# A change to a kernel

A Trainium2 kernel in raw Bass. Each change is traced through the code before it is run; then its result is given, and at the end why.

## The inputs

From the reference program:

~~~python
kernel_name = 'mk_perceiver_d2_seqx_r8_5a59be'
~~~

The reference program's inputs, by name, type and shape:

~~~text
x: float32 [16, 64, 256]
ctx_512: float32 [16, 1601, 64]
L0_xattn_Wq: float32 [2048, 256]
L0_xattn_w_kc_q: float32 [16, 128, 192]
L0_xattn_w_kc_kv: float32 [16, 128, 64]
L0_xattn_W_qr: float32 [16, 192, 64]
L0_xattn_W_kr: float32 [16, 64, 64]
L0_xattn_Wo: float32 [256, 2048]
L0_attn_W_q: float32 [256, 256]
L0_attn_W_k: float32 [256, 256]
L0_attn_W_v: float32 [256, 256]
L0_attn_W_o: float32 [256, 256]
L0_ffn_gate_w: float32 [16, 256]
L0_ffn_w_gate: float32 [16, 256, 176]
L0_ffn_w_up: float32 [16, 256, 176]
L0_ffn_w_down: float32 [16, 176, 256]
L0_ffn_sw_gate: float32 [256, 352]
L0_ffn_sw_up: float32 [256, 352]
L0_ffn_sw_down: float32 [352, 256]
L1_xattn_Wq: float32 [256, 256]
L1_xattn_Wkv_expand: float32 [512, 64]
L1_xattn_Wout: float32 [256, 256]
L1_attn_ln_w: float32 [256]
L1_attn_ln_b: float32 [256]
L1_attn_Wk: float32 [256, 256]
L1_attn_Wv: float32 [256, 256]
L1_attn_Wr: float32 [256, 256]
L1_attn_Wo: float32 [256, 256]
L1_attn_mix_k: float32 [256]
L1_attn_mix_v: float32 [256]
L1_attn_mix_r: float32 [256]
L1_attn_time_decay: float32 [256]
L1_attn_current_token_weight: float32 [256]
L1_ffn_gate_w: float32 [64, 256]
L1_ffn_gu_w: float32 [64, 128, 256]
L1_ffn_dp_w: float32 [64, 256, 64]
L1_ffn_sh_gate_w: float32 [64, 256]
L1_ffn_sh_up_w: float32 [64, 256]
L1_ffn_sh_down_w: float32 [256, 64]
L1_ffn_sh_gate1_w: float32 [1, 256]
~~~

## The kernel

This version passes the check below. Parts that the changes do not touch are left out, as marked.

~~~python
from contextlib import ExitStack
import concourse.bass as bass
from concourse import mybir
F32 = mybir.dt.float32
F32R = mybir.dt.float32r
BF16 = mybir.dt.bfloat16
ALU = mybir.AluOpType
ACT = mybir.ActivationFunctionType
AX = mybir.AxisListType
P = 128
BATCH, SEQ, HID = 16, 64, 256
TOK = BATCH * SEQ
TILES = TOK // P
HC = HID // P
BLK = 512
EPS = 1e-5
NEG = -1.0e30
HEADS = 16
# ... lines 19 to 39 left out
    def link(ins):
        n[0] += 1
        ins.then_inc(sem, 1)
        eng.wait_ge(sem, n[0])
    return link
def layernorm(nc, sems, name, X, ident, outs, affine=None, s_affine=None, twice=False, loads=None, x_load=None):
    with ExitStack() as ctx:
# ... lines 47 to 52 left out
        psT = [ctx.enter_context(nc.psum_tensor(f"{name}_psT{i}", [P, BLK], F32)) for i in range(4)]
        s_dve, s_var, s_sd, s_xn, s_tr, s_hi, s_lo = (
            sem(n) for n in ("dve", "var", "sd", "xn", "tr", "hi", "lo"))
        with nc.Block() as block:
# ... lines 57 to 61 left out
            def _(dve):
                link = chain(dve, s_dve)
                def normalise(n, x, signal):
# ... lines 65 to 72 left out
                    dve.tensor_scalar(var[:, :], mv[:, :, 1], EPS, None, ALU.add).then_inc(s_var, 1)
                    dve.wait_ge(s_sd, n + 1)
                    link(dve.reciprocal(r0[:, :], sd[:, :]))
                    link(dve.tensor_tensor(t0[:, :], r0[:, :], r0[:, :], ALU.mult))
                    link(dve.tensor_tensor(t0[:, :], t0[:, :], var[:, :], ALU.mult))
                    link(dve.tensor_scalar(t0[:, :], t0[:, :], -0.5, 1.5, ALU.mult, ALU.add))
                    link(dve.tensor_tensor(rstd[:, :], r0[:, :], t0[:, :], ALU.mult))
                    for t in range(TILES):
                        last = dve.tensor_scalar(xn[:, t, :], x[:, t, :], mv[:, t, 0:1], rstd[:, t:t + 1],
                                                 ALU.subtract, ALU.mult)
# ... lines 83 to 85 left out
                if twice:
                    link(normalise(0, X, False))
                    link(dve.tensor_tensor(X[:, :, :], X[:, :, :], xn[:, :, :], ALU.add))
                    normalise(1, xn, True)
                else:
                    normalise(0, X, True)
                if affine is not None:
                    dve.wait_ge(s_affine, 16)
                for g in range(4):
                    c, half = g % 2, g // 2
                    cols = slice(half * BLK, half * BLK + BLK)
                    if len(outs) == 2:
                        dve.wait_ge(s_hi, g + 1)
                        dve.tensor_tensor(outs[1][:, c, cols], psT[g][:, :], outs[0][:, c, cols].bitcast(F32),
                                          ALU.subtract).then_inc(s_lo, 1)
                    elif g % 2:
                        dve.wait_ge(s_tr, g + 1)
                        if affine is None:
                            dve.tensor_copy(outs[0][:, c, cols], psT[g][:, :]).then_inc(s_lo, 1)
                        else:
                            w, b = affine
                            dve.tensor_scalar(outs[0][:, c, cols], psT[g][:, :], w[:, c:c + 1], b[:, c:c + 1],
                                              ALU.mult, ALU.add).then_inc(s_lo, 1)
            @block.tensor
            def _(pe):
                for g in range(4):
                    c, half = g % 2, g // 2
                    for j in range(4):
# ... lines 114 to 116 left out
                        last = pe.transpose(psT[g][:, j * P:(j + 1) * P], xn[:, t, c * P:(c + 1) * P], ident[:, :])
                    last.then_inc(s_tr, 1)
            @block.scalar
            def _(act):
# ... lines 121 to 125 left out
                for g in range(4):
                    c, half = g % 2, g // 2
                    cols = slice(half * BLK, half * BLK + BLK)
                    if len(outs) == 2:
                        act.wait_ge(s_tr, g + 1)
                        act.activation(outs[0][:, c, cols], psT[g][:, :], ACT.Copy).then_inc(s_hi, 1)
                    elif g % 2 == 0:
                        act.wait_ge(s_tr, g + 1)
                        if affine is None:
                            act.activation(outs[0][:, c, cols], psT[g][:, :], ACT.Copy).then_inc(s_hi, 1)
                        else:
                            w, b = affine
                            act.activation(outs[0][:, c, cols], psT[g][:, :], ACT.Identity,
# ... lines 139 to 143 left out
def make_rope(nc, sems, ctx, raw, s_raw, cosN, sinN, KV):
# ... lines 145 to 148 left out
    def piece(pool, b, bk, u):
# ... lines 150 to 155 left out
        pool.tensor_tensor(ta, raw[:, k0:k1, :], c, ALU.mult).then_inc(s_prod, 1)
        pool.tensor_tensor(tb[:, :, 0:H], raw[:, k0:k1, H:DC], s[:, :, 0:H], ALU.mult).then_inc(s_prod, 1)
        pool.tensor_tensor(tb[:, :, H:DC], raw[:, k0:k1, 0:H], s[:, :, H:DC], ALU.mult).then_inc(s_prod, 1)
        pool.wait_ge(s_prod, (b * 7 + u) * 3 + 3)
        pool.tensor_tensor(KV[bk % 4][:, k0:k1, :], ta, tb, ALU.add).then_inc(s_rope, 1)
# ... lines 161 to 256 left out
def latent_attention(nc, sems, X, xnT, ident, Md, V, src, raw, s_raw, KV, rope, s_rope):
    with ExitStack() as ctx:
        sb = lambda n, s, d=F32: ctx.enter_context(nc.sbuf_tensor("la_" + n, s, d))
        sem = lambda n: sems("la_" + n)
        ps = lambda n, w: ctx.enter_context(nc.psum_tensor("la_" + n, [P, w], F32))
# ... lines 262 to 274 left out
        psT = [ps(f"psT{i}", BLK) for i in range(3)]
        psV = [ps(f"psV{i}", BLK) for i in range(2)]
        psM = ps("psM", BLK)
        (s_sA, s_sB, s_mxA, s_mxB, s_m, s_mT, s_mrow, s_tp, s_ex, s_add, s_part, s_sum, s_sm,
         s_pv, s_rs, s_ctx, s_msc, s_mhi, s_mlo, s_zero) = (
            sem(n) for n in ("sA", "sB", "mxA", "mxB", "m", "mT", "mrow", "tp", "ex", "add", "part", "sum",
# ... lines 281 to 289 left out
        def place(kt):
            return kt if kt < 4 else 4 if kt == KT - 1 else kt + 2
# ... lines 292 to 300 left out
        def rows(kt):
            return KLAST if kt == KT - 1 else P
        def tiles(g):
            return range(2 * g, min(2 * g + 2, KT))
        def k_round(pe, slot, g):
            for j, kt in enumerate(range(8 * g, min(8 * g + 8, KT), 2)):
                n = rows(kt)
                last = pe.transpose(psM[:, j * P:j * P + n], KV[slot][0:n, kt:kt + 2, :].rearrange("p t d -> p (t d)"),
# ... lines 309 to 352 left out
        def exponents(pe, n, pt, g):
# ... lines 354 to 361 left out
            for j, kt in enumerate(tiles(g)):
                m = rows(kt)
                o = psT[g % 3][0:m, j * QP:(j + 1) * QP]
                pe.matmul(o, KThi[bb][:, kt * P:kt * P + m], queries(pt, 0, 4), start=True, stop=False)
                last = pe.matmul(o, KTlo[bb][:, kt * P:kt * P + m], Qm[pt % 2][:, :], start=False, stop=True)
            last.then_inc(s_tp, 1)
        def values(pe, quad, pt, kslot, kts):
# ... lines 369 to 372 left out
            for kt in kts:
                n = rows(kt)
                for k in range(2):
                    last = pe.matmul(psV[pt // 2 % 2][64 * k:64 * k + 64, 0:QP], KV[kslot][0:n, kt, :],
                                     PT[(pt + k) % 4][0:n, place(kt), :], start=(kt == 0), stop=(kt == KT - 1))
# ... lines 378 to 408 left out
        with nc.Block() as block:
# ... lines 410 to 419 left out
            def _(pool):
                def partial(n, pt):
# ... lines 422 to 425 left out
                    pool.tensor_tensor(part[:, :, :], p[:, 6:10, :], p[:, 10:14, :], ALU.add).then_inc(s_add, 1)
                    pool.wait_ge(s_add, 2 * n + 1)
                    pool.tensor_tensor(part[:, 0:2, :], part[:, 0:2, :], part[:, 2:4, :], ALU.add).then_inc(s_add, 1)
                    pool.wait_ge(s_add, 2 * n + 2)
                    pool.tensor_tensor(p[:, PARTIAL, :], part[:, 0, :], part[:, 1, :], ALU.add).then_inc(s_part, 1)
# ... lines 431 to 444 left out
            def _(pe):
# ... lines 446 to 459 left out
                def step(i, pt, last):
# ... lines 461 to 486 left out
                for pt in range(PB):
                    step(0, pt, False)
                with pe.Fori(1, TURNS - 1) as i:
                    for pt in range(PB):
                        step(i, pt, False)
                for pt in range(PB):
                    step(TURNS - 1, pt, True)
# ... lines 494 to 497 left out
            def _(act):
# ... lines 499 to 522 left out
                def exps(n, pt, quad, g):
# ... lines 524 to 529 left out
                    act.activation(PT[pt % 4][0:m, place(kts[0]):place(kts[0]) + len(kts), :].rearrange("p t q -> p (t q)"),
                                   psT[g % 3][0:m, 0:QP * len(kts)], ACT.Exp).then_inc(s_ex, 1)
# ... lines 532 to 556 left out
            def _(dve):
# ... lines 558 to 593 left out
                def maximum_a(n, k):
                    dve.wait_ge(s_sA, n * 2 + k + 1)
                    dve.tensor_reduce(nm[:, k, 0:1], psS[:, 0:KA], AX.X, ALU.max, negate=True).then_inc(s_mxA, 1)
                def maximum_b(n, k):
                    U = n * 2 + k
                    dve.wait_ge(s_sB, U + 1)
                    dve.tensor_reduce(nm[:, k, 1:2], psS[:, 0:KB], AX.X, ALU.max, negate=True).then_inc(s_mxB, 1)
# ... lines 601 to 604 left out
                def sum_tiles(n, pt, quad):
# ... lines 606 to 609 left out
                    dve.tensor_reduce(sums[pt % 2][:, :], PT[pt % 4][:, 0:6, :].rearrange("p t q -> p q t"),
                                      AX.X, ALU.add).then_inc(s_sum, 1)
                def quotient(quad, b, qq, half):
# ... lines 613 to 618 left out
                    dve.tensor_tensor(ctx_all[:, h:h + 2, bass.ds(b, 1), :].rearrange("p j b s -> p j (b s)"),
                                      psV[qq][:, q].rearrange("p (j s) -> p j s", j=2),
                                      rsum[:, q].rearrange("p (j s) -> p j s", j=2), ALU.mult).then_inc(s_ctx, 1)
# ... lines 622 to 625 left out
                def turn(i, last, steps):
                    for pt in steps:
# ... lines 628 to 649 left out
        s_o, s_x = sem("o"), sem("x")
        psO = [psS, psM]
        with nc.Block() as block:
            @block.tensor
            def _(pe):
                for t in range(TILES):
# ... lines 656 to 661 left out
                    last.then_inc(s_o, 1)
            @block.vector
            def _(dve):
                for t in range(TILES):
                    dve.wait_ge(s_o, t + 1)
                    dve.tensor_tensor(X[:, t, :], X[:, t, :], psO[t % 2][:, 0:HID], ALU.add).then_inc(s_x, 1)
def head_attention(nc, sems, name, X, qin, ident, wq, s_w, mask_value, keys, values, out_w):
    shared = values is None
    with ExitStack() as ctx:
        sb = lambda n, s, d=F32: ctx.enter_context(nc.sbuf_tensor(f"{name}_{n}", s, d))
        sem = lambda n: sems(f"{name}_{n}")
        ps = lambda n: ctx.enter_context(nc.psum_tensor(f"{name}_{n}", [P, BLK], F32))
# ... lines 674 to 685 left out
        E = [sb(f"E{i}", [P, HEADS, SEQ]) for i in range(2)]
        mx, sm, rs = (sb(n, [P, HEADS]) for n in ("mx", "sm", "rs"))
        if shared:
            v = sb("v", [P, TILES, HID])
            pbar = sb("pbar", [P, 2, SEQ])
            pbT = sb("pbT", [P, P])
            blockmask = sb("blockmask", [P, P])
# ... lines 693 to 700 left out
        psT = [ps("psT0"), ps("psT1")]
        s_pool, s_c2, s_z, s_p, s_pe, s_kb, s_kbp, s_s, s_dch, s_D, s_E, s_rs, s_En, s_free = (
            sem(n) for n in ("pool", "c2", "z", "p", "pe", "kb", "kbp", "s", "dch", "D", "E", "rs", "En", "free"))
        s_a, s_ae, s_b, s_be, s_o, s_oe, s_f, s_fe = (sem(n) for n in ("a", "ae", "b", "be", "o", "oe", "f", "fe"))
        s_D2 = sem("D2")
        NV = TILES if shared else BATCH // 2
        def steps(T):
            return [(k, T - k) for k in range(5) if 0 <= T - k < TILES]
        with nc.Block() as block:
            @block.gpsimd
            def _(pool):
# ... lines 712 to 714 left out
                if shared:
                    link(pool.memset(blockmask[:, :], 0.0))
                    for k in range(2):
                        link(pool.memset(blockmask[64 * k:64 * k + 64, 64 * k:64 * k + 64], 1.0))
# ... lines 719 to 729 left out
                for blk in range(2):
                    pool.wait_ge(s_pe, 4 + 2 * (blk + 1))
                    for b in range(8 * blk + 1, 8 * blk + 8, 2):
                        for c in range(HC):
                            last = pool.tensor_tensor(
                                kblk[:, c, b, :, :],
                                kT[:, c, b * SEQ:(b + 1) * SEQ].unsqueeze(1).broadcast_to([P, HPC, SEQ]),
                                headmask[:, :].unsqueeze(2).broadcast_to([P, HPC, SEQ]), ALU.mult)
                        last.then_inc(s_kbp, 1)
                for T in range(TILES):
                    pool.wait_ge(s_rs, T + 1)
                    e = E[T % 2]
                    pool.tensor_tensor(e[:, :, :], e[:, :, :], rs[:, :].unsqueeze(2).broadcast_to([P, HEADS, SEQ]),
                                       ALU.mult).then_inc(s_En, 1)
            @block.tensor
            def _(pe):
# ... lines 746 to 763 left out
                for g in range(NV):
                    o = bank()
                    if shared:
# ... lines 767 to 776 left out
                    n += 1
                pe.wait_ge(s_pe, n)
                pe.wait_ge(s_c2, 1)
                pe.wait_ge(s_z, 1 if shared else 2)
                def tail(k, T):
                    if k == 1 and shared:
                        pe.wait_ge(s_a, T + 1)
                        if T:
                            pe.wait_ge(s_ae, T)
                        pe.transpose(psT[0][:, 0:P], pbar[:, :, :].rearrange("p a k -> p (a k)"),
                                     ident[:, :]).then_inc(s_b, 1)
                    elif k == 1:
                        pe.wait_ge(s_En, T + 1)
                        for g in range(2):
                            if T:
                                pe.wait_ge(s_ae, 2 * T - 1 + g)
                            for j in range(4):
                                last = pe.transpose(psT[g][:, j * P:(j + 1) * P],
                                                    E[T % 2][:, 8 * g + 2 * j:8 * g + 2 * j + 2, :].rearrange(
                                                        "p h k -> p (h k)"), ident[:, :])
                            last.then_inc(s_b, 1)
                    elif k == 2 and shared:
                        pe.wait_ge(s_ae, T + 1)
                        if T:
                            pe.wait_ge(s_oe, T)
                        for c in range(HC):
                            last = pe.matmul(psT[1][:, c * P:(c + 1) * P], v[:, T, c * P:(c + 1) * P], pbT[:, :],
                                             start=True, stop=True)
                        last.then_inc(s_o, 1)
                    elif k == 2:
                        pe.wait_ge(s_ae, 2 * T + 2)
                        if T:
                            pe.wait_ge(s_o, T)
                        if T >= 2:
                            pe.wait_ge(s_fe, T - 1)
                        for p in range(PAIRS):
                            for bb in range(2):
                                last = pe.matmul(psP[0][64 * bb:64 * bb + 64, 32 * p:32 * p + 32],
                                                 AT[:, p, 64 * bb:64 * bb + 64],
                                                 vblk[:, 2 * T + bb, p, :, :].rearrange("p a d -> p (a d)"),
                                                 start=True, stop=True)
                        last.then_inc(s_be, 1)
                    elif k == 3 and not shared:
                        pe.wait_ge(s_o, T + 1)
                        if T:
                            pe.wait_ge(s_oe, T)
                        for c in range(HC):
                            last = pe.transpose(psP[1][:, c * P:(c + 1) * P], Os[:, c * P:(c + 1) * P], ident[:, :])
                        last.then_inc(s_D2, 1)
                        pe.wait_ge(s_oe, T + 1)
                        pe.wait_ge(s_o, min(T + 2, TILES))
                        if T:
                            pe.wait_ge(s_fe, T)
                        for c in range(HC):
                            last = pe.matmul(psP[0][:, HID:2 * HID], oT[:, c, :], out_w[:, c, :],
                                             start=(c == 0), stop=(c == HC - 1))
                        last.then_inc(s_f, 1)
                    elif k == 3:
                        pe.wait_ge(s_oe, T + 1)
                        if T:
                            pe.wait_ge(s_fe, T)
                        for c in range(HC):
                            last = pe.matmul(psP[0][:, 0:HID], oT[:, c, :], out_w[:, c, :],
                                             start=(c == 0), stop=(c == HC - 1))
                        last.then_inc(s_f, 1)
                def scores(T):
                    pe.wait_ge(s_kb, T + 1)
                    pe.wait_ge(s_kbp, T + 1)
                    if T >= 2:
                        pe.wait_ge(s_D, T - 1)
                    for c in range(HC):
                        for bb in range(2):
                            pe.matmul(psS[T % 2][c][64 * bb:64 * bb + 64, :], identb[:, 64 * bb:64 * bb + 64],
                                      causal[:, :, :].rearrange("p h k -> p (h k)"), start=True, stop=False)
                        for bb in range(2):
                            b = 2 * T + bb
                            last = pe.matmul(psS[T % 2][c][64 * bb:64 * bb + 64, :],
                                             qT[:, c, b * SEQ:(b + 1) * SEQ],
                                             kblk[:, c, b, :, :].rearrange("p h k -> p (h k)"),
                                             start=False, stop=True)
# ... lines 857 to 866 stand in the diff
                n = 0
                for dst in (qT, kT):
                    for blk in range(2):
                        for oc in range(HC):
                            act.wait_ge(s_p, n + 1)
                            act.activation(dst[:, oc, blk * BLK:(blk + 1) * BLK], psP[n % 2][:, :],
                                           ACT.Copy).then_inc(s_pe, 1)
                            n += 1
                if not shared:
                    act.wait_ge(s_z, 2)
                for g in range(NV):
                    act.wait_ge(s_p, n + 1)
                    if shared:
                        act.activation(v[:, g, :], psP[n % 2][:, 0:HID], ACT.Copy).then_inc(s_pe, 1)
                    else:
                        for half in range(2):
                            src_ = psP[n % 2][64 * half:64 * half + 64, :].rearrange(
                                "p (b j a d) -> p b j a d", b=2, j=PAIRS, a=2)
                            for bb in range(2):
                                last = act.activation(vblk[64 * half:64 * half + 64, 2 * g + bb, :, half, :],
                                                      src_[:, bb, :, half, :], ACT.Copy)
                        last.then_inc(s_pe, 1)
                    n += 1
                for step in range(TILES + 4):
                    for k, T in steps(step):
                        if k == 0:
                            act.wait_ge(s_D, T + 1)
                            if T >= 2:
                                if shared:
                                    act.wait_ge(s_a, T - 1)
                                else:
                                    act.wait_ge(s_b, 2 * T - 2)
                            act.activation(E[T % 2][:, :, :], D[T % 2][:, :, :], ACT.Exp, scale=scale).then_inc(s_E, 1)
                        elif k == 1 and not shared:
                            if T:
                                act.wait_ge(s_be, T)
                            for g in range(2):
                                act.wait_ge(s_b, 2 * T + g + 1)
                                act.activation(AT[:, 4 * g:4 * g + 4, :].rearrange("p j q -> p (j q)"), psT[g][:, :],
                                               ACT.Copy).then_inc(s_ae, 1)
                        elif k == 2 and shared:
                            act.wait_ge(s_o, T + 1)
                            if T:
                                act.wait_ge(s_f, T)
                            act.activation(oT[:, :, :].rearrange("p c t -> p (c t)"), psT[1][:, 0:HID],
                                           ACT.Copy).then_inc(s_oe, 1)
                        elif k == 2:
                            act.wait_ge(s_be, T + 1)
                            if T:
                                act.wait_ge(s_D2, T)
                            act.activation(Os[:, :], psP[0][:, 0:HID], ACT.Copy).then_inc(s_o, 1)
            @block.vector
            def _(dve):
                link = chain(dve, s_dch)
                dve.tensor_copy(identb[:, :], ident[:, :]).then_inc(s_z, 1)
                dve.wait_ge(s_c2, 1)
                for blk in range(2):
                    dve.wait_ge(s_pe, 4 + 2 * (blk + 1))
                    for b in range(8 * blk, 8 * blk + 8, 2):
                        for c in range(HC):
                            last = dve.tensor_tensor(
                                kblk[:, c, b, :, :],
                                kT[:, c, b * SEQ:(b + 1) * SEQ].unsqueeze(1).broadcast_to([P, HPC, SEQ]),
                                headmask[:, :].unsqueeze(2).broadcast_to([P, HPC, SEQ]), ALU.mult)
                        last.then_inc(s_kb, 1)
                for step in range(TILES + 4):
                    for k, T in steps(step):
                        if k == 0:
                            s3 = [psS[T % 2][c][:, :].rearrange("p (h k) -> p h k", h=HPC) for c in range(HC)]
                            dve.wait_ge(s_s, T + 1)
                            for c in range(HC):
                                last = dve.tensor_reduce(mx[:, c * HPC:(c + 1) * HPC], s3[c], AX.X, ALU.max)
                            link(last)
                            if T >= 2:
                                dve.wait_ge(s_E, T - 1)
                            for c in range(HC):
                                last = dve.tensor_tensor(D[T % 2][:, c * HPC:(c + 1) * HPC, :], s3[c],
# ... lines 944 to 965 stand in the diff
                                if T:
                                    dve.wait_ge(s_f, T)
                                dve.tensor_copy(oT[:, :, :].rearrange("p c t -> p (c t)"),
                                                psP[1][:, 0:HID]).then_inc(s_oe, 1)
# ... lines 970 to 981 stand in the diff
        sem = lambda n: sems(f"{name}_{n}")
        ps = lambda n: ctx.enter_context(nc.psum_tensor(f"{name}_{n}", [P, BLK], F32))
        EW = router.shape[-1]
        SW = 6 * P
        WW = SW + P
        Wraw = [sb(f"Wraw{i}", [P, WW]) for i in range(2)]
        Whi = [sb(f"Whi{i}", [P, WW], F32R) for i in range(2)]
        Wlo = [sb(f"Wlo{i}", [P, SW], F32R) for i in range(2)]
        rw = sb("rw", [P, HC, EW])
        rhi, rlo = sb("rhi", [P, HC, EW], F32R), sb("rlo", [P, HC, EW], F32R)
        L = sb("L", [P, TILES, EW])
        m8 = sb("m8", [P, TILES, 8])
        gt, eq, cum, rst, ex = (sb(n, [P, TILES, E]) for n in ("gt", "eq", "cum", "rst", "ex"))
        need, ssum, rsum, sg = (sb(n, [P, TILES]) for n in ("need", "ssum", "rsum", "sg"))
        cmb = [sb(f"cmb{i}", [P, TILES, P]) for i in range(2 if gated else 1)]
        cT = [sb(f"cT{i}", [P, TOK], F32R) for i in range(2 if gated else 1)]
        a = [sb(f"a{i}", [P, BLK]) for i in range(2)]
        t = sb("t", [P, BLK])
        h = [sb(f"h{i}", [P, BLK]) for i in range(2)]
        hhi = [sb(f"hhi{i}", [P, BLK], F32R) for i in range(2)]
        hlo = [sb(f"hlo{i}", [P, BLK], F32R) for i in range(2)]
        yT = sb("yT", [P, HC, TOK])
        acc = [[ps(f"acc{o}{b}") for b in range(2)] for o in range(HC)]
        psG = [ps("psG0"), ps("psG1")]
        psU, psC = ps("psU"), ps("psC")
        s_wr = [sem(f"wr{i}") for i in range(2)]
        (s_r, s_rs, s_l, s_le, s_dch, s_z, s_e, s_c, s_ct, s_cte, s_whi, s_wlo, s_g, s_u, s_cc, s_a, s_t, s_h, s_hhi,
         s_hlo, s_d, s_y, s_ye, s_yv, s_tr, s_x) = (
            sem(n) for n in ("r", "rs", "l", "le", "dch", "z", "e", "c", "ct", "cte", "whi", "wlo", "g", "u", "cc",
                             "a", "t", "h", "hhi", "hlo", "d", "y", "ye", "yv", "tr", "x"))
        NC = len(cT)
        LAST = NT - 1
        def tiles(eng, body):
            for j in range(3):
                body(j, j % 2)
            with eng.Fori(1, (NT - 3) // 2) as i:
                body(2 * i + 1, 1)
                body(2 * i + 2, 0)
            body(LAST - 1, 1)
            body(LAST, 0)
        with nc.Block() as block:
            @block.sync
            def _(sp):
                sp.dma_start(rw[:], router).then_inc(s_r, 16)
                def load(j, slot):
                    if not isinstance(j, int) or j >= 2:
                        sp.wait_ge(s_wlo, j - 1)
                    sp.dma_start(Wraw[slot][:, :], stream[j]).then_inc(s_wr[slot], 16)
                tiles(sp, load)
                if out is not None:
                    view = out.rearrange("(t p) h -> p t h", p=P)
                    for T in range(TILES):
                        sp.wait_ge(s_x, T + 1)
                        sp.dma_start(view[:, T, :], X[:, T, :]).then_inc(s_out, 16)
                    sp.wait_ge(s_out, 16 * TILES)
            @block.gpsimd
            def _(pool):
                pool.memset(rst[:, :, :], 1.0).then_inc(s_z, 1)
                for c in cmb:
                    pool.memset(c[:, :, :], 0.0).then_inc(s_z, 1)
                pool.wait_ge(s_z, 1 + NC)
                pool.memset(rst[:, :, 0:1], 0.0).then_inc(s_z, 1)
                if not gated:
                    pool.memset(cmb[0][:, :, E:E + 1], 1.0).then_inc(s_z, 1)
                def split_lo(j, slot):
                    pool.wait_ge(s_whi, j + 1)
                    pool.tensor_tensor(Wlo[slot][:, :], Wraw[slot][:, 0:SW], Whi[slot][:, 0:SW].bitcast(F32),
                                       ALU.subtract).then_inc(s_wlo, 1)
                def tile(j, slot):
                    for blk in range(2):
                        r = 2 * j + blk
                        pool.wait_ge(s_hhi, r + 1)
                        pool.tensor_tensor(hlo[blk][:, :], h[blk][:, :], hhi[blk][:, :].bitcast(F32),
                                           ALU.subtract).then_inc(s_hlo, 1)
                        if blk == 0 and not (isinstance(j, int) and j == LAST):
                            split_lo(j + 1, 1 - slot)
                split_lo(0, 0)
                tiles(pool, tile)
            @block.tensor
            def _(pe):
# ... lines 1062 to 1093 left out
                def tile(j, slot):
                    const = isinstance(j, int)
                    for blk in range(2):
# ... lines 1097 to 1100 left out
                        if not (const and r < 2):
                            pe.wait_ge(s_a, r - 1)
# ... lines 1103 to 1131 left out
            def _(act):
# ... lines 1133 to 1138 left out
                if gated:
                    act.activation(sg[:, :], L[:, :, E], ACT.Exp, scale=-1.0).then_inc(s_e, 1)
# ... lines 1141 to 1153 left out
                def tile(j, slot):
                    for blk in range(2):
# ... lines 1156 to 1159 left out
                        act.activation(a[blk][:, :], psG[blk][:, :], ACT.Silu).then_inc(s_a, 1)
# ... lines 1161 to 1172 left out
            def _(dve):
# ... lines 1174 to 1179 left out
                for T in range(TILES):
                    last = dve.max(m8[:, T, :], L[:, T, 0:E])
                link(last)
                wide = lambda col: col.broadcast_to([P, TILES, E])
                logits, kth = L[:, :, 0:E], m8[:, :, K - 1:K]
# ... lines 1185 to 1187 left out
                dve.tensor_reduce(need[:, :], gt[:, :, :], AX.X, ALU.add)
                flat = lambda x: x[:, :, :].rearrange("p t e -> p (t e)")
                link(dve.tensor_tensor_scan(flat(cum), flat(rst), flat(eq), 0.0, ALU.mult, ALU.add))
                link(dve.tensor_scalar(need[:, :], need[:, :], -1.0, float(K), ALU.mult, ALU.add))
                link(dve.tensor_tensor(cum[:, :, :], cum[:, :, :], need[:, :].unsqueeze(2).broadcast_to([P, TILES, E]),
                                       ALU.is_le))
                link(dve.tensor_tensor(eq[:, :, :], eq[:, :, :], cum[:, :, :], ALU.mult))
                link(dve.tensor_tensor(gt[:, :, :], gt[:, :, :], eq[:, :, :], ALU.add))
                dve.wait_ge(s_e, 3 if gated else 2)
                link(dve.tensor_tensor(ex[:, :, :], ex[:, :, :], gt[:, :, :], ALU.mult))
                link(dve.tensor_reduce(ssum[:, :], ex[:, :, :], AX.X, ALU.add))
                link(dve.reciprocal(rsum[:, :], ssum[:, :]))
                link(dve.tensor_tensor(ex[:, :, :], ex[:, :, :], rsum[:, :].unsqueeze(2).broadcast_to([P, TILES, E]),
                                       ALU.mult))
                lo0 = E if gated else E + 1
                link(dve.tensor_copy(cmb[0][:, :, 0:E].bitcast(F32R), ex[:, :, :]))
                last = dve.tensor_tensor(cmb[0][:, :, lo0:lo0 + E], ex[:, :, :], cmb[0][:, :, 0:E], ALU.subtract)
                if gated:
                    link(dve.tensor_scalar(sg[:, :], sg[:, :], 1.0, None, ALU.add))
# ... lines 1207 to 1210 left out
                def tile(j, slot):
                    for blk in range(2):
                        r = 2 * j + blk
                        dve.wait_ge(s_a, r + 1)
                        dve.wait_ge(s_u, r + 1)
                        dve.tensor_tensor(t[:, :], a[blk][:, :], psU[:, :], ALU.mult).then_inc(s_t, 1)
# ... lines 1217 to 1220 left out
                        dve.tensor_tensor(h[blk][:, :], t[:, :], psC[:, :], ALU.mult).then_inc(s_h, 1)
# ... lines 1222 to 1226 left out
                for T in range(TILES):
                    dve.wait_ge(s_tr, T + 1)
                    dve.tensor_tensor(X[:, T, :], X[:, T, :], banks[T % 4][:, 0:HID], ALU.add).then_inc(s_x, 1)
def time_mix(nc, sems, X, xT, w, cols, s_w):
    with ExitStack() as ctx:
# ... lines 1232 to 1245 left out
        s_dch, s_pch, s_mix, s_pr, s_ev, s_dy, s_np, s_arg, s_exp, s_ekv, s_p2, s_rw, s_o, s_x, s_z, s_den = (
# ... lines 1247 to 1250 left out
        before = lambda x, c: x[:, c, :].rearrange("p (b t) -> p b t", t=SEQ)[:, :, 0:SEQ - 1]
        with nc.Block() as block:
            @block.tensor
            def _(pe):
# ... lines 1255 to 1268 left out
                for T in range(TILES):
# ... lines 1270 to 1272 left out
                    last.then_inc(s_o, 1)
# ... lines 1274 to 1286 left out
            def _(pool):
# ... lines 1288 to 1291 left out
                for c in range(HC):
                    pool.wait_ge(s_exp, 4 * c + 2)
                    pool.tensor_tensor(dx[:, c, :], ek[:, c, :], v[:, c, :], ALU.mult).then_inc(s_ekv, 1)
                    pool.wait_ge(s_exp, 4 * c + 4)
                    pool.tensor_tensor(sx[:, c, :], ec[:, c, :], v[:, c, :], ALU.mult).then_inc(s_p2, 1)
                    pool.wait_ge(s_den, c + 1)
                    pool.tensor_tensor(normp[:, c, :], ep[:, c, :], den[:, c, 0:TOK], ALU.mult).then_inc(s_p2, 1)
            @block.vector
            def _(dve):
# ... lines 1301 to 1306 left out
                for m, mix in enumerate(("mix_k", "mix_v", "mix_r")):
                    for c in range(HC):
                        dve.scalar_tensor_tensor(mixed[m][:, c, :], dx[:, c, :], cols[mix][:, c:c + 1], sx[:, c, :],
                                                 ALU.mult, ALU.add).then_inc(s_mix, 1)
                dve.wait_ge(s_dy, 1)
                dve.wait_ge(s_z, 4)
                link(dve.tensor_scalar(decay[:, :], decay[:, :], -1.0, None, ALU.mult))
                for c in range(HC):
                    link(dve.tensor_scalar(dec[:, c, :], xT[:, c, :], 0.0, decay[:, c:c + 1], ALU.mult, ALU.add))
# ... lines 1316 to 1318 left out
                for c in range(HC):
                    link(dve.tensor_tensor_scan(norm[:, c, :], dec[:, c, :], k[:, c, :], NEG, ALU.add, ALU.max))
                    link(dve.tensor_copy(rest(normp, c), before(norm, c)))
                    dve.scalar_tensor_tensor(ed[:, c, :], normp[:, c, :], decay[:, c:c + 1], norm[:, c, :],
                                             ALU.add, ALU.subtract).then_inc(s_arg, 1)
                    dve.tensor_tensor(ek[:, c, :], k[:, c, :], norm[:, c, :], ALU.subtract).then_inc(s_arg, 1)
                    link(dve.scalar_tensor_tensor(cn[:, c, :], k[:, c, :], cw[:, c:c + 1], normp[:, c, :],
                                                  ALU.add, ALU.max))
                    dve.tensor_tensor(ep[:, c, :], normp[:, c, :], cn[:, c, :], ALU.subtract).then_inc(s_arg, 1)
                    dve.scalar_tensor_tensor(ec[:, c, :], k[:, c, :], cw[:, c:c + 1], cn[:, c, :],
                                             ALU.add, ALU.subtract).then_inc(s_arg, 1)
                for c in range(HC):
                    dve.wait_ge(s_exp, 4 * c + 2)
                    dve.tensor_tensor_scan(den[:, c, 1:TOK + 1], ed[:, c, :], ek[:, c, :], 0.0,
                                           ALU.mult, ALU.add).then_inc(s_den, 1)
                    dve.wait_ge(s_ekv, c + 1)
                    link(dve.tensor_tensor_scan(num[:, c, 1:TOK + 1], ed[:, c, :], dx[:, c, :], 0.0,
                                                ALU.mult, ALU.add))
                    dve.wait_ge(s_exp, 4 * c + 4)
                    link(dve.tensor_tensor(cn[:, c, :], ep[:, c, :], num[:, c, 0:TOK], ALU.mult))
                    dve.wait_ge(s_p2, 2 * c + 1)
                    link(dve.tensor_tensor(cn[:, c, :], cn[:, c, :], sx[:, c, :], ALU.add))
                    dve.wait_ge(s_p2, 2 * c + 2)
                    link(dve.tensor_tensor(dec[:, c, :], normp[:, c, :], ec[:, c, :], ALU.add))
                    link(dve.reciprocal(dec[:, c, :], dec[:, c, :]))
                    link(dve.tensor_tensor(cn[:, c, :], cn[:, c, :], dec[:, c, :], ALU.mult))
                    dve.wait_ge(s_ev, 12)
                    dve.tensor_tensor(rwkv[:, c, :], cn[:, c, :], r[:, c, :], ALU.mult).then_inc(s_rw, 1)
                for T in range(TILES):
                    dve.wait_ge(s_o, T + 1)
                    dve.tensor_tensor(X[:, T, :], X[:, T, :], bank[T][:, 0:HID], ALU.add).then_inc(s_x, 1)
def perceiver(nc, src, out, upto=99, start=0):
    with ExitStack() as top:
        sb = lambda n, s, d=F32: top.enter_context(nc.sbuf_tensor(n, s, d))
        sem = lambda n: nc.alloc_semaphore(n)
        sems = Semaphores(nc)
        X = sb("X", [P, TILES, HID])
# ... lines 1356 to 1359 left out
        if start:
            with nc.Block() as block:
# ... lines 1362 to 1368 left out
                def _(sp):
                    for k in range(2):
                        sp.dma_start(X[:, 4 * k:4 * k + 4, :], x_view[:, 4 * k:4 * k + 4, :]).then_inc(s_x[k], 16)
                    sp.wait_ge(s_x[0], 16)
                    sp.wait_ge(s_x[1], 16)
        if start == 0:
          with ExitStack() as ctx:
# ... lines 1376 to 1385 left out
            with ExitStack() as wctx:
                w = latent_weight_buffers(nc, wctx)
                s_w = {n: sems("w_" + n) for n in w}
                with nc.Block() as block:
# ... lines 1390 to 1399 left out
                    def _(sp):
                        for k in range(2):
                            sp.dma_start(X[:, 4 * k:4 * k + 4, :], x_view[:, 4 * k:4 * k + 4, :]).then_inc(s_x[k], 16)
# ... lines 1403 to 1411 left out
                layernorm(nc, sems, "ln0", X, ident, (xnT,), loads=loads, x_load=s_x)
                latent_weights(nc, sems, Md, V, w, s_w, src, raw, s_raw, rope, s_rope)
            latent_attention(nc, sems, X, xnT, ident, Md, V, src, raw, s_raw, KV, rope, s_rope)
            sems.recycle()
        if start <= 1 < upto:
          with ExitStack() as ctx:
# ... lines 1418 to 1424 left out
            layernorm(nc, sems, "ln1", X, ident, (xnT,), loads=loads)
            head_attention(nc, sems, "a0", X, xnT, ident, w["a0_wq"], list(s_w.values()), -1.0e9,
                           (w["a0_wk"], xnT, w["a0_wv"]), None, w["a0_wo"])
        if start <= 2 < upto:
          with ExitStack() as ctx:
            s3 = lambda n, s, d=F32: ctx.enter_context(nc.sbuf_tensor(n, s, d))
            xhi, xlo = s3("f0_xhi", [P, HC, TOK], F32R), s3("f0_xlo", [P, HC, TOK], F32R)
            layernorm(nc, sems, "ln2", X, ident, (xhi, xlo))
            experts(nc, sems, "f0", X, xhi, xlo, ident, src["f0_stream"], src["f0_router"], 16, 4, 25, False)
            sems.recycle()
        if start <= 3 < upto:
          with ExitStack() as ctx:
# ... lines 1437 to 1445 left out
            layernorm(nc, sems, "ln3", X, ident, (xnT,), loads=loads)
            head_attention(nc, sems, "x1", X, xnT, ident, w["x1_wq"], list(s_w.values()), NEG,
                           (w["x1_wk"], w["x1_lat"], w["x1_wv"]), "latent", w["x1_wo"])
        if start <= 4 < upto:
          with ExitStack() as ctx:
# ... lines 1451 to 1463 left out
            layernorm(nc, sems, "ln4", X, ident, (xT,), affine=(col["ln_w"], col["ln_b"]), s_affine=s_cols, twice=True,
                      loads=loads)
            time_mix(nc, sems, X, xT, w, col, s_w)
        if start <= 5 < upto:
          with ExitStack() as ctx:
            s6 = lambda n, s, d=F32: ctx.enter_context(nc.sbuf_tensor(n, s, d))
            xhi, xlo = s6("f1_xhi", [P, HC, TOK], F32R), s6("f1_xlo", [P, HC, TOK], F32R)
            layernorm(nc, sems, "ln5", X, ident, (xhi, xlo))
            experts(nc, sems, "f1", X, xhi, xlo, ident, src["f1_stream"], src["f1_router"], 64, 8, 33, True, out, s_out)
        else:
            with nc.Block() as block:
                @block.sync
                def _(sp):
                    sp.dma_start(out.rearrange("(t p) h -> p t h", p=P), X[:]).then_inc(s_out, 16)
# ... lines 1478 to 1506 left out
def layouts(a):
# ... lines 1508 to 1537 left out
    E, I, NT = 16, 176, 25
    flat = lambda w: w.transpose(1, 0, 2).reshape(HID, -1)
    owner = np.minimum(np.arange(NT * P) // I, E)
    sel = np.zeros((P, NT * P), np.float32)
    for half in range(2):
        sel[owner + (E + 1) * half, np.arange(NT * P)] = 1.0
    d["f0_stream"] = stream(np.concatenate([flat(a["L0_ffn_w_gate"]), a["L0_ffn_sw_gate"]], 1),
                            np.concatenate([flat(a["L0_ffn_w_up"]), a["L0_ffn_sw_up"]], 1),
                            np.concatenate([a["L0_ffn_w_down"].reshape(E * I, HID), a["L0_ffn_sw_down"]], 0), sel, NT)
    d["f0_router"] = by_chunk(a["L0_ffn_gate_w"].T)
    E, I, NT = 64, 64, 33
    sel = np.zeros((P, NT * P), np.float32)
    n = np.arange(E * I)
    for half in range(2):
        sel[n // I + E * half, n] = 1.0
        sel[half, E * I:E * I + I] = 1.0
    gu = a["L1_ffn_gu_w"]
    to_cols = lambda w: w.transpose(2, 0, 1).reshape(HID, -1)
    d["f1_stream"] = stream(np.concatenate([to_cols(gu[:, :I]), a["L1_ffn_sh_gate_w"].T], 1),
                            np.concatenate([to_cols(gu[:, I:]), a["L1_ffn_sh_up_w"].T], 1),
                            np.concatenate([a["L1_ffn_dp_w"].transpose(0, 2, 1).reshape(E * I, HID),
# ... lines 1559 to 1562 left out
~~~

## The check

Each version is built for the chip and then run in the instruction-level simulator with its race detector on. The run must end, and the outputs must be finite and agree with the reference within bounds. A version can fail by a data race, a semaphore race, a deadlock, NaN or inf, wrong values, a read of memory that it has not written, or a refusal by the build. The simulator fills memory that was never written with NaN and refuses most reads of bytes that still belong to an earlier tile. The race detector takes semaphore waits and drains, with what follows from them, as order. Queue order serves between TensorE's matmuls and transposes, except in the row-tile case below; on another engine it does not order a compute instruction's write after an earlier compute instruction's read, whatever the distance. It also counts as data races, when nothing orders them, two engines on one PSUM bank and 32-partition quadrant, reads included; two matmuls from different row tiles of one tiling mode into one bank and quadrant; and two Pool instructions in which different Q7 cores both read or both write the same 16 partitions, the cores being counted from each operand's start partition. A wait on an engine's compute instruction covers its earlier compute instructions. Most reads of SBUF or PSUM bytes last written under another tensor's name are refused, padding included.

## Change 1, to the kernel above

~~~diff
--- before.py
+++ after.py
@@ -857,10 +857,13 @@
                     last.then_inc(s_s, 1)
                 scores(0)
                 for step in range(TILES + 4):
+                    for k, T in steps(step):
+                        if k >= 2:
+                            tail(k, T)
                     if step + 1 < TILES:
                         scores(step + 1)
                     for k, T in steps(step):
-                        if k > 0:
+                        if k == 1:
                             tail(k, T)
             @block.scalar
             def _(act):
@@ -944,22 +947,6 @@
                                                          mx[:, c * HPC:(c + 1) * HPC].unsqueeze(2).broadcast_to(
                                                              [P, HPC, SEQ]), ALU.subtract)
                             last.then_inc(s_D, 1)
-                        if k == 1:
-                            if shared:
-                                dve.wait_ge(s_En, T + 1)
-                                if T:
-                                    dve.wait_ge(s_b, T)
-                                for a in range(2):
-                                    last = dve.tensor_reduce(pbar[:, a, :], E[T % 2][:, :, :].rearrange("p h k -> p k h"),
-                                                             AX.X, ALU.add) if a == 0 else \
-                                        dve.tensor_copy(pbar[:, 1, :], pbar[:, 0, :])
-                                    if a == 0:
-                                        link(last)
-                                last.then_inc(s_a, 1)
-                                dve.wait_ge(s_b, T + 1)
-                                if T:
-                                    dve.wait_ge(s_o, T)
-                                dve.tensor_tensor(pbT[:, :], psT[0][:, 0:P], blockmask[:, :], ALU.mult).then_inc(s_ae, 1)
                         if k == 3:
                             if not shared:
                                 dve.wait_ge(s_D2, T + 1)
@@ -970,12 +957,31 @@
                             dve.wait_ge(s_f, T + 1)
                             o = psP[0][:, 0:HID] if shared else psP[0][:, HID:2 * HID]
                             dve.tensor_tensor(X[:, T, :], X[:, T, :], o, ALU.add).then_inc(s_fe, 1)
+                    for k, T in steps(step):
+                        if k == 1 and shared:
+                            dve.wait_ge(s_En, T + 1)
+                            if T:
+                                dve.wait_ge(s_b, T)
+                            for a in range(2):
+                                last = dve.tensor_reduce(pbar[:, a, :], E[T % 2][:, :, :].rearrange("p h k -> p k h"),
+                                                         AX.X, ALU.add) if a == 0 else \
+                                    dve.tensor_copy(pbar[:, 1, :], pbar[:, 0, :])
+                                if a == 0:
+                                    link(last)
+                            last.then_inc(s_a, 1)
+                    for k, T in steps(step):
                         if k == 0:
                             dve.wait_ge(s_E, T + 1)
                             link(dve.tensor_reduce(sm[:, :], E[T % 2][:, :, :], AX.X, ALU.add))
                             if T:
                                 dve.wait_ge(s_En, T)
                             dve.reciprocal(rs[:, :], sm[:, :]).then_inc(s_rs, 1)
+                    for k, T in steps(step):
+                        if k == 1 and shared:
+                            dve.wait_ge(s_b, T + 1)
+                            if T:
+                                dve.wait_ge(s_o, T)
+                            dve.tensor_tensor(pbT[:, :], psT[0][:, 0:P], blockmask[:, :], ALU.mult).then_inc(s_ae, 1)
 def experts(nc, sems, name, X, xhi, xlo, ident, stream, router, E, K, NT, gated, out=None, s_out=None):
     with ExitStack() as ctx:
         sb = lambda n, s, d=F32: ctx.enter_context(nc.sbuf_tensor(f"{name}_{n}", s, d))
~~~

### Trace

1. The diff, hunk by hunk.
 - PE loop in `head_attention`: each step now issues `tail` for k >= 2, then `scores(step + 1)`, then `tail` for k == 1. It was scores, then k = 1, 2, 3. Banks psP, psT and psS; semaphores s_o, s_oe, s_D2, s_f, s_b and s_be.
 - DVE, removed k == 1 block (shared): pbar, pbT, psT[0], s_a, s_ae, with its waits on s_En, s_b and s_o.
 - DVE, added: pbar work after k == 3, then the k == 0 sum/reciprocal in a loop of its own, then pbT last. Every removed wait reappears with the same value.
 - No new buffer, bank, shape or semaphore, so no space sum is needed.

2. Line numbers settle the k == 3 block. The first DVE hunk ends at 965, lines 966 to 969 are printed, and 970 is `dve.wait_ge(s_f, T + 1)`. The X add therefore belongs to k == 3, T = step-3. `steps(s)` gives T = s, s-1, s-2, s-3 for k = 0..3.

3. Shared call (a0), orders at step s.
 - PE: tail2(s-2) needs s_ae >= s-1, s_oe >= s-2. tail3(s-3) needs s_oe >= s-2, s_fe >= s-3. scores(s+1) needs s_D >= s. tail1(s-1) needs s_a >= s, s_ae >= s-1.
 - DVE: D(s); X add (s_f >= s-2); pbar (s_En >= s, s_b >= s-1); sum (s_E >= s+1); pbT (s_b >= s, s_o >= s-1).
 - ACT: exp(s) needs s_D >= s+1, s_a >= s-1. oT(s-2) needs s_o >= s-1, s_f >= s-2.

4. Can a0 cycle? At s = 0, D(0), exp(0) and rs(0) run. At s = 1, PE issues scores(2) with s_D >= 1, then tail1(0) after s_a = 1; DVE finishes with pbT, s_ae = 1. At s = 4, tail2(2) needs s_ae 3 from DVE step 3, and tail3(1) needs s_oe 2 from ACT step 3, whose s_o 2 comes from PE step 3. scores(5) needs s_D 4, from DVE step 3. tail1(3) needs s_a 4: DVE step 4 passes D(4) (scores(4) was issued at PE step 3), the X add (s_f 2, just issued) and pbar. pbT then needs s_b 4 and s_o 3, both from PE step 4. At s = 10 only tail3(7) and X add(7) remain: s_oe 8 comes from ACT step 9. No cycle.

5. Does a moved access in a0 lose an order? pbar at step s overwrites what tail1(s-2) read; s_b >= s-1 covers it. The exp into E[(s+1)%2] waits s_a >= s, behind the pbar reduction of E[(s-1)%2], which itself came after s_En. pbT's rewrite waits s_o >= s-1, covering tail2(s-2). psT[0] is rewritten after s_ae >= s-1 and psT[1] after s_oe >= s-2. rs is rewritten after s_En >= s. For mx, s_E >= s+1 in the sum stage follows ACT's wait on s_D >= s+1, so the earlier read of mx is complete. sm is covered by the link on the next max. psS, psT and psP are separate full banks. These close.

6. Non-shared call (x1 passes `"latent"` as values, so `shared` is False). Here `tail` for k == 3 has more waits: `pe.wait_ge(s_o, T + 1)`, transposes into psP[1] with s_D2, `pe.wait_ge(s_oe, T + 1)`, then `pe.wait_ge(s_o, min(T + 2, TILES))`. The last asks for the Os copy of the next tile. Who supplies it, and what stands before it?

7. In this branch s_o is raised only by ACT at k == 2: `act.activation(Os[:, :], psP[0][:, 0:HID], ACT.Copy).then_inc(s_o, 1)`. ACT walks `steps(step)` with k ascending, so its k == 1 work for T = step-1 precedes the k == 2 work for T = step-2. The k == 1 work waits `act.wait_ge(s_b, 2 * T + g + 1)`, and s_b is raised only by PE's tail1 of the same T.

8. By hand on PE.
 - Step 0: scores(0) before the loop, then scores(1).
 - Step 1: scores(2), then tail1(0), s_b = 2. ACT step 1 makes s_ae = 2.
 - Step 2: tail2(0) needs s_ae >= 2, then s_be = 1. scores(3) needs s_D >= 2. tail1(1) needs s_En >= 2 and s_ae >= 1, 2; then s_b = 4.
 - ACT step 2: exp(2) needs s_b >= 2; AT(1) needs s_be >= 1 and s_b 3, 4, then s_ae = 4; Os(0) needs s_be >= 1, then s_o = 1.
 - Step 3: tail2(1) needs s_ae >= 4 and s_o >= 1, then s_be = 2. tail3(0) passes s_o >= 1, transposes Os, s_D2 = 1. It waits s_oe >= 1, which DVE step 3 gives after D(3), since scores(3) was issued at PE step 2 and s_E >= 2 is met. It next waits s_o >= min(2, 8) = 2.

9. Can s_o reach 2? Os(1) is at ACT step 3. ACT first does exp(3): s_D >= 4 from DVE's D(3), s_b >= 4 met. It then does AT(2): s_be >= 2 is met, and `wait_ge(s_b, 5)` needs tail1(2). In the new PE order tail1(2) is issued at step 3 after tail3(0), which is itself waiting for s_o >= 2. PE stands at s_o = 1, ACT at s_b = 4, and neither queue can pass its wait. The former order issued tail1(2) before tail3(0), which supplied s_b 5 and 6.

10. Does another engine break the circle? DVE raises s_oe = 1, then waits for s_f >= 1 from the same tail3(0). Pool can only wait on s_rs. Neither raises s_o or s_b in this branch. In the general case tail3(s-3) needs s_o >= s-1, which needs s_b = 2s from tail1(s-1) of the same step, issued later. The circle closes at the first trip, s = 3, on every schedule.

11. Is anything met before it in x1? tail2(1) rewrites psP[0] only after s_o >= 1, so ACT's read is finished. The psP[1] transpose follows the projections, drained by the wait on s_pe. No earlier race appears.

12. Weighing: a0 is expected to complete with its reordered accesses covered. x1 is then expected to stop for certain, PE waiting for s_o to reach 2 while ACT waits for s_b to reach 5. The forecast is a deadlock.

Verdict before the run: it deadlocks (chance of passing: 3 in 100).

### Result

The version deadlocked.

~~~text
DeadlockException: Deadlock detected!
simulate(): machine quiescent with 22 timeline(s) still parked — deadlock:
  core 0 I-10732: parked on SemWait { wait: SyncWait { sync_type: semaphore, id: 127, ant_name: Some("x1_rs"), wait_mode: sem_ge_imm, wait_value: Some(4), wait_reg: None }, receive_overhead_ns: 35 }
  core 0 I-10911: parked on SemWait { wait: SyncWait { sync_type: semaphore, id: 134, ant_name: Some("x1_o"), wait_mode: sem_ge_imm, wait_value: Some(2), wait_reg: None }, receive_overhead_ns: 29 }
  core 0 I-11282: parked on SemWait { wait: SyncWait { sync_type: semaphore, id: 132, ant_name: Some("x1_b"), wait_mode: sem_ge_imm, wait_value: Some(5), wait_reg: None }, receive_overhead_ns: 8 }
[cut]
~~~

## Trying a fix

Steps 8 and 9 found it: `x1_o` >= 2 is PE inside `tail(3, 0)`, `x1_b` >= 5 is ACT awaiting `tail(1, 2)`; `x1_rs` >= 4 is Pool, downstream. The message is cut. In x1, k == 3 must follow k == 1; k == 2 may stay early.

~~~diff
--- before.py
+++ after.py
@@ -859,10 +859,10 @@
                 for step in range(TILES + 4):
                     for k, T in steps(step):
-                        if k >= 2:
+                        if k == 2 or (k == 3 and shared):
                             tail(k, T)
                     if step + 1 < TILES:
                         scores(step + 1)
                     for k, T in steps(step):
-                        if k == 1:
+                        if k == 1 or (k == 3 and not shared):
                             tail(k, T)
             @block.scalar
~~~

At step 3 `tail(1, 2)` now raises s_b to 6 before `tail(3, 0)`; ACT copies AT(2), then Os(1) after s_D2 = 1, so s_o reaches 2. DVE's later sum needs s_f from that step's k == 3, whose suppliers do not need the sum. The order of k == 2 before k == 3 on psP[0] stays, with its s_o and s_fe waits. The a0 order is unchanged. A race hidden behind the deadlock remains the smaller risk. Chance of passing: 90 in 100.

The patched version passed the check.

The run confirms that x1 now ends and that the check finds no race in the patched order; the patched version was not run on a chip. The patch cures the fault. It gives up part of the change: in x1, k == 3 again follows `scores` and k == 1. "k == 3 must follow k == 1" is too strict: only its late `s_o` wait, with the output matmuls behind it, must follow, and that while ACT takes k == 1 before k == 2. Moving only those lines is untried.

## Why change 1 failed

Each engine's own program runs its waits in order, so a wait may stand only behind everything that its supplier needs from the same queue. The rule comes from the code: `pe.wait_ge(s_o, min(T + 2, TILES))` asks for the next tile's copy, and ACT's ascending k puts that copy behind a wait on `tail` for k == 1. Before the change PE also took k ascending, which protected these lines. A chip would hang too (not run), since no increment outside the circle exists.

The trace in hindsight. The forecast of a deadlock was right, and step 9 decided it. Step 10's account of DVE held at `s_f` >= 1 fits Pool's printed wait, because the fourth reciprocal follows that X add. The printed parked waits are x1's, so the run got through a0, which bears out step 4's finding of no cycle there. The patched version keeps the a0 reordering of PE and DVE and passes, so the simulator supports step 5's closures; no chip run does.

To carry over. When one engine's pipeline stages are reordered in a helper with two variants, rerun the waits of each variant against the other engines' stage order; a wait for the next tile's result, such as `s_o` >= T + 2, may depend on a stage that now stands later in the same queue.
